# A change to a kernel

A Trainium2 kernel in raw Bass. Each change is traced through the code before it is run; then its result is given, and at the end why.

## The inputs

The reference program's inputs, by name, type and shape:

~~~text
x: float32 [16, 512, 512]
ctx_1024: float32 [16, 512, 512]
mask_Bx1xSxS2_fk1: float32 [16, 1, 512, 512]
L0_xattn_Wq: float32 [512, 1024]
L0_xattn_bq: float32 [1024]
L0_xattn_Wk: float32 [512, 1024]
L0_xattn_bk: float32 [1024]
L0_xattn_Wv: float32 [512, 1024]
L0_xattn_bv: float32 [1024]
L0_xattn_Wo: float32 [1024, 512]
L0_xattn_bo: float32 [512]
L0_xattn_gamma: float32 [512]
L0_xattn_beta: float32 [512]
~~~

## The kernel

This version passes the check below. Parts that the changes do not touch are left out, as marked.

~~~python
from contextlib import ExitStack
import concourse.bass as bass
from concourse import mybir
F32 = mybir.dt.float32
F32R = mybir.dt.float32r
ALU = mybir.AluOpType
ACT = mybir.ActivationFunctionType
P = 128
B, S, D = 16, 512, 512
H, DH = 16, 64
GROUPS = 2
GH = H // GROUPS
GW = GH * DH
PAIRS = GH // 2
QT, KT, DT = S // P, S // P, D // P
SCORE_SCALE = 1.0 / 8.0
LN_EPS = 1e-05
# ... lines 18 to 30 stand in the diff
    return [(name[0], int(name[1]), part) for part in parts]
SCHEDULE = [
    (some("O0", 0, 1, 2) + some("O1", 0, 1, 2) + some("O2", 0) + some("O0", 3) + some("O1", 3) + some("O2", 1),
# ... lines 34 to 43 left out
PARTS = {}
for _slot, (_parts, _counts) in enumerate(SCHEDULE):
    assert sum(_counts) == len(_parts)
    for _step, _count in enumerate(_counts):
        PARTS[_slot, _step], _parts = _parts[:_count], _parts[_count:]
LN_STEPS = {
    (1, 4): ("stats", 0), (1, 6): ("stats", 1), (2, 0): ("aggregate", 0), (2, 1): ("stats", 2), (2, 2): ("aggregate", 1),
# ... lines 51 to 64 stand in the diff
        def sb(name, shape, dt=F32):
            return ctx.enter_context(nc.sbuf_tensor(name, shape, dt))
        def ps(name, shape):
            return ctx.enter_context(nc.psum_tensor(name, shape, F32))
        def sem(name):
            return ctx.enter_context(nc.semaphore(name))
        partial = nc.dram_tensor("partial", (B, S, D), F32, kind="Internal").ap()
        w_hi = {w: sb(f"w{w}_hi", [P, DT, GW], F32R) for w in "qkv"}
        w_lo = {w: sb(f"w{w}_lo", [P, DT, GW], F32R) for w in "qkv"}
        w_hi["o"] = sb("wo_hi", [P, PAIRS, D], F32R)
        w_lo["o"] = sb("wo_lo", [P, PAIRS, D], F32R)
# ... lines 76 to 79 left out
        mask_sb = sb("mask_sb", [P, QT, S])
        acc = sb("acc", [P, QT, D])
        raw = sb("raw", [P, RAW_SLOTS, D])
        probs = sb("probs", [P, 2, QT, S])
        pT_hi = sb("pT_hi", [P, KT, S], F32R)
        pT_lo = sb("pT_lo", [P, KT, S], F32R)
        ctxT_hi = sb("ctxT_hi", [P, PAIRS, S], F32R)
        ctxT_lo = sb("ctxT_lo", [P, PAIRS, S], F32R)
        ctxT = sb("ctxT", [P, S])
        gamma_b, beta_b, bo_b = sb("gamma_b", [P, D]), sb("beta_b", [P, D]), sb("bo_b", [P, D])
        ident = sb("ident", [P, P])
# ... lines 91 to 96 stand in the diff
        score_ps = ps("score_ps", [P, SCORE_BANKS, S])
# ... lines 98 to 107 stand in the diff
        acc_in = [sem(f"acc_in{q}") for q in range(QT)]
        stored = [sem(f"stored{q}") for q in range(QT)]
# ... lines 110 to 119 stand in the diff
        max_negated = sem("max_negated")
        exp_done = sem("exp_done")
# ... lines 122 to 131 left out
        out_ready = sem("out_ready")
        acc_added = sem("acc_added")
# ... lines 134 to 138 left out
        centered = sem("centered")
        normed = sem("normed")
# ... lines 141 to 176 stand in the diff
            view = v_sb[:, tile, :].rearrange("p (j a e) -> p j a e", a=4, e=DH)
            return view[:, :, 1:3, :] if half else view[:, :, 0:4:3, :]
# ... lines 179 to 189 stand in the diff
                src, t = (x, j) if j < QT else (c, j - QT)
# ... lines 191 to 197 stand in the diff
            def load_mask(n, b, q):
                if not (isinstance(n, int) and n == 0):
                    sp.wait_ge(masked, (n * GH - 1) * QT + q + 1 + SCORE_BANKS)
                sp.dma_start(mask_sb[:, q, :], mask[b, 0, q * P:(q + 1) * P, :]).then_inc(mask_in[q], DMA)
            def load_acc(g, it, b, q):
                if not (isinstance(it, int) and it == 0):
                    sp.wait_ge(stored[q], it * DMA)
                src = (x, partial)[g]
                sp.dma_start(acc[:, q, :], src[b, q * P:(q + 1) * P, :]).then_inc(acc_in[q], DMA)
            def store(g, it, b, q):
                if g == 0:
                    sp.wait_ge(acc_added, out_no(it, q))
                else:
# ... lines 211 to 267 stand in the diff
        def _(pe):
            def three_products(bank, lhs, rhs, tile, is_first, is_last):
                nc.tensor.matmul(bank, lhs(0, tile), rhs(0, tile), start=is_first, stop=False)
                nc.tensor.matmul(bank, lhs(1, tile), rhs(0, tile), start=False, stop=False)
                return nc.tensor.matmul(bank, lhs(0, tile), rhs(1, tile), start=False, stop=is_last)
            def fill(n, kind, k, part, free):
# ... lines 274 to 279 stand in the diff
                    pe.wait_ge(raw_in[j % RAW_SLOTS], (n * (ROW_TILES // RAW_SLOTS) + j // RAW_SLOTS + 1) * DMA)
                    for t in range(DT):
                        mm = nc.tensor.transpose(bank[:, t * P:(t + 1) * P], raw[:, j % RAW_SLOTS, t * P:(t + 1) * P],
                                                 ident[:, :])
# ... lines 284 to 296 stand in the diff
                    if is_last:
                        mm.then_inc(v_ready, 1)
                else:
                    if k == 0:
                        pe.wait_ge(ctx_split, n * PAIRS + part + 1)
                    mm = three_products(bank, lambda a, t: (ctxT_hi, ctxT_lo)[a][:, t, k * P:(k + 1) * P],
                                        lambda r, t: (w_hi, w_lo)[r]["o"][:, t, :], part, is_first, is_last)
                    if is_last:
                        mm.then_inc(out_ready, 1)
# ... lines 306 to 312 stand in the diff
                qs = q_stack[:, par, ab, q * P:(q + 1) * P]
                nc.tensor.matmul(bank, qs, k_twice[:, par, ab, 0, :], start=True, stop=False)
                nc.tensor.matmul(bank, qs, k_twice[:, par, ab, 1, :], start=False, stop=True).then_inc(s_ready, 1)
            def transposes(it, h, t):
                if t == 0:
                    pe.wait_ge(p_ready, (it * GH + h + 1) * QT)
                pe.wait_ge(pT_split, (it * GH + h) * KT + t + 1)
                for q in range(QT):
                    mm = nc.tensor.transpose(pT_ps[:, t % PT_BANKS, q * P:(q + 1) * P],
                                             probs[:, h % 2, q, t * P:(t + 1) * P], ident[:, :])
# ... lines 323 to 329 stand in the diff
                v = v_sb[:, t, h * P:(h + 1) * P]
                nc.tensor.matmul(ctx_ps[:, :], v, pT_hi[:, t, :], start=(t == 0), stop=False)
                mm = nc.tensor.matmul(ctx_ps[:, :], v, pT_lo[:, t, :], start=False, stop=(t == KT - 1))
# ... lines 333 to 358 stand in the diff
                    for step in range(8):
                        if step < 4:
# ... lines 361 to 386 stand in the diff
                    nc.scalar.activation(columns_of(kind, 0, k), bank.rearrange("p (t s) -> p t s", t=DT),
                                         ACT.Copy).then_inc(tile_hi, 1)
                elif kind == "V":
                    act.wait_ge(v_ready, n * KT + k + 1)
# ... lines 391 to 406 stand in the diff
                    nc.scalar.activation(probs[:, h % 2, q, :], probs[:, h % 2, q, :], ACT.Exp,
                                         bias=neg_max[:, h % 2, q:q + 1],
                                         accum_out=row_sum[:, h % 2, q:q + 1]).then_inc(exp_done, 1)
            def transposed_hi(it, h, t):
                act.wait_ge(t_ready, (it * GH + h) * KT + t + 1)
                nc.scalar.activation(pT_hi[:, t, :], pT_ps[:, t % PT_BANKS, :], ACT.Copy).then_inc(pT_hi_done, 1)
            def cross(it, h):
                act.wait_ge(pv_ready, it * GH + h + 1)
                if h % 2 == 0 and not (isinstance(it, int) and it == 0 and h == 0):
# ... lines 416 to 436 stand in the diff
                            transposed_hi(it, slot, step)
# ... lines 438 to 456 stand in the diff
                if h == 0:
                    dve.wait_ge(mask_in[q], (n + 1) * DMA)
                wait_alone(dve, s_ready, (n * GH + h) * QT + q + 1)
                nc.vector.tensor_tensor_reduce(
                    out=probs[:, h % 2, q, :], in0=score_ps[:, q % SCORE_BANKS, :], in1=mask_sb[:, q, :],
                    scale=SCORE_SCALE, scalar=-3.0e38, op0=ALU.mult, op1=ALU.max,
                    accum_out=row_max[:, h % 2, q:q + 1]).then_inc(masked, 1)
            def invert_sums(n, h, half):
                dve.wait_ge(exp_done, (n * GH + h) * QT + 2 * half + 2)
                cols = slice(2 * half, 2 * half + 2)
                nc.vector.reciprocal(inv_sum[:, h % 2, cols], row_sum[:, h % 2, cols]).then_inc(sum_inverted, 1)
            def transposed_lo(it, h, t):
# ... lines 469 to 505 stand in the diff
                n = it - B
                if operation == "stats":
                    dve.wait_ge(acc_added, out_no(it, q))
                    nc.vector.bn_stats(stats[:, q, :], acc[:, q, :]).then_inc(stats_done, 1)
                elif operation == "aggregate":
                    wait_alone(dve, stats_done, n * QT + q + 1)
                    nc.vector.bn_aggr(moments[:, q, :], stats[:, q, :]).then_inc(moments_done, 1)
                elif operation == "center":
                    dve.wait_ge(moments_done, n * QT + q + 1)
                    nc.vector.scalar_tensor_tensor(
                        out=acc[:, q, :], in0=acc[:, q, :], scalar=moments[:, q, 0:1], in1=gamma_b[:, :],
                        op0=ALU.subtract, op1=ALU.mult).then_inc(centered, 1)
                else:
                    dve.wait_ge(rstd_done, n + 1)
                    dve.wait_ge(centered, n * QT + q + 1)
# ... lines 521 to 572 stand in the diff
            nc.gpsimd.memset(eps4[:, :], LN_EPS).then_inc(consts_set, 1)
            nc.gpsimd.memset(half4[:, :], -0.5).then_inc(consts_set, 1)
            pool.wait_ge(consts_set, 3)
            nc.gpsimd.affine_select(out=ident[:, :], in_=ident[:, :], compare_op=ALU.not_equal, fill=1.0, base=0,
                                    pattern=[[-1, P]], channel_multiplier=1).then_inc(consts_set, 1)
            def negate_max(n, h, half):
                wait_alone(pool, masked, (n * GH + h) * QT + 2 * half + 2 + SCORE_BANKS)
                cols = slice(2 * half, 2 * half + 2)
                nc.gpsimd.tensor_scalar(neg_max[:, h % 2, cols], row_max[:, h % 2, cols], -1.0, 1.0, ALU.mult,
                                        ALU.mult).then_inc(max_negated, 1)
            def normalize(n, h, half):
                wait_alone(pool, sum_inverted, (n * GH + h) * 2 + half + 1)
                for q in (2 * half, 2 * half + 1):
                    nc.gpsimd.tensor_scalar(probs[:, h % 2, q, :], probs[:, h % 2, q, :], inv_sum[:, h % 2, q:q + 1],
                                            1.0, ALU.mult, ALU.mult).then_inc(p_ready, 1)
            def split_context(it, p):
                i = it * PAIRS + p + 1
                if p == 0 and not (isinstance(it, int) and it == 0):
                    pool.wait_ge(out_ready, out_no(it - 1, QT - 1))
                wait_alone(pool, ctx_added, it * GH + 2 * p + 2 + CTX_BANKS)
                nc.gpsimd.tensor_scalar(ctxT_hi[:, p, :], ctxT[:, :], 1.0, 1.0, ALU.mult,
                                        ALU.mult).then_inc(ctx_hi_done, 1)
                pool.wait_ge(ctx_hi_done, i)
                nc.gpsimd.tensor_tensor(ctxT_lo[:, p, :], ctxT[:, :], ctxT_hi[:, p, :],
                                        ALU.subtract).then_inc(ctx_split, 1)
            def add_bo(it, q):
                pool.wait_ge(acc_in[q], (it + 1) * DMA)
                nc.gpsimd.tensor_tensor(acc[:, q, :], acc[:, q, :], bo_b[:, :], ALU.add).then_inc(bo_added, 1)
            def inverse_deviation(it):
                n = it - B
                pool.wait_ge(moments_done, (n + 1) * QT)
# ... lines 604 to 640 stand in the diff
    import numpy as _np
    import concourse.bacc as _bacc
# ... lines 643 to 650 left out
    args.append(nc.dram_tensor("out_0", (B, S, D), F32, kind="ExternalOutput").ap())
# ... lines 652 to 654 left out
~~~

## The check

Each version is built for the chip and then run in the instruction-level simulator with its race detector on. The run must end, and the outputs must be finite and agree with the reference within bounds. A version can fail by a data race, a semaphore race, a deadlock, NaN or inf, wrong values, a read of memory that it has not written, or a refusal by the build. The simulator fills memory that was never written with NaN and refuses most reads of bytes that still belong to an earlier tile. The race detector takes semaphore waits and drains, with what follows from them, as order. Queue order serves between TensorE's matmuls and transposes, except in the row-tile case below; on another engine it does not order a compute instruction's write after an earlier compute instruction's read, whatever the distance. It also counts as data races, when nothing orders them, two engines on one PSUM bank and 32-partition quadrant, reads included; two matmuls from different row tiles of one tiling mode into one bank and quadrant; and two Pool instructions in which different Q7 cores both read or both write the same 16 partitions, the cores being counted from each operand's start partition. A wait on an engine's compute instruction covers its earlier compute instructions. Most reads of SBUF or PSUM bytes last written under another tensor's name are refused, padding included.

## Change 1, to the kernel above

~~~diff
--- before.py
+++ after.py
@@ -18,13 +18,14 @@
 RAW_SLOTS = 4
 ROW_TILES = QT + KT
 SPLIT_TILES = ROW_TILES + KT
+LAST = GROUPS * B - 1
 DMA = 16
 SCORE_BANKS, PT_BANKS, CTX_BANKS = 2, 2, 1
 FILL_PARTS = {"Q": DT, "K": DT, "V": DT, "O": PAIRS, "X": 1, "C": 1}
 FILL_BANKS = 3
 FILL_BANK = dict(zip(
     "O0 O1 O2 Q2 K2 O3 Q3 X0 K3 X1 X2 X3 C0 C1 Q0 C2 C3 K0 V0 Q1 K1 V1 V2 V3".split(),
-    (2, 1, 0, 2, 1, 0, 2, 1, 0, 2, 1, 0, 2, 1, 0, 1, 2, 1, 0, 2, 1, 2, 1, 0)))
+    (1, 2, 0, 2, 1, 0, 2, 1, 0, 2, 1, 0, 2, 1, 0, 2, 1, 2, 0, 1, 2, 1, 2, 0)))
 def whole(*names):
     return [(name[0], int(name[1]), part) for name in names for part in range(FILL_PARTS[name[0]])]
 def some(name, *parts):
@@ -51,14 +52,22 @@
     (2, 5): ("center", 0), (2, 6): ("stats", 3), (2, 7): ("center", 1), (3, 0): ("aggregate", 2),
     (3, 1): ("aggregate", 3), (5, 5): ("center", 2), (5, 6): ("center", 3),
     (7, 0): ("scale", 0), (7, 1): ("scale", 1), (7, 2): ("scale", 2), (7, 3): ("scale", 3)}
-PROLOGUE_FILLS = [("X", t) for t in range(QT)] + [("C", t) for t in range(KT)] + \
-    [("Q", 0), ("K", 0), ("Q", 1), ("K", 1)] + [("V", t) for t in range(KT)]
+PROLOGUE_FILLS = [("X", t) for t in range(QT)] + [("Q", 0), ("Q", 1)] + [("C", t) for t in range(KT)] + \
+    [("K", 0), ("K", 1)] + [("V", t) for t in range(KT)]
 def is_ahead(kind, k):
     return kind in "XCV" or (kind in "KQ" and k < 2)
-def parts_of(slot, step, first, last):
-    return [p for p in PARTS[slot, step] if not (p[0] == "O" and first) and not (is_ahead(p[0], p[1]) and last)]
-def fills(slot, step, first, last):
-    return [(kind, k) for kind, k, part in parts_of(slot, step, first, last) if part == FILL_PARTS[kind] - 1]
+def parts_of(slot, step, start, end):
+    return [p for p in PARTS[slot, step] if not (p[0] == "O" and start) and not (is_ahead(p[0], p[1]) and end)]
+def fills(slot, step, start, end):
+    return [(kind, k) for kind, k, part in parts_of(slot, step, start, end) if part == FILL_PARTS[kind] - 1]
+WEIGHT_ORDER = ("qkvo", "vqko")
+WEIGHTS_AT = {(1, 7): ("v", 0), (2, 5): ("v", 1), (3, 0): ("q", 0), (3, 5): ("q", 1), (4, 0): ("k", 0), (4, 5): ("k", 1)}
+OUT_WEIGHTS_AT = {(4, 4): ("o", 0), (5, 4): ("o", 1)}
+def weights_at(g, slot, step, first, last):
+    table = WEIGHTS_AT if last and g < GROUPS - 1 else OUT_WEIGHTS_AT if first and g > 0 else {}
+    return [table[slot, step]] if (slot, step) in table else []
+def weight_no(g, w, half):
+    return 8 * g + 2 * WEIGHT_ORDER[g].index(w) + half + 1
 def cross_attention(nc, x, c, mask, wq, bq, wk, bk, wv, bv, wo, bo, gamma, beta, out):
     ctx = ExitStack()
     with ctx:
@@ -91,6 +100,7 @@
         bias_col = {n: sb(f"b{n}_col", [P, GROUPS * PAIRS]) for n in "qkv"}
         row_max, neg_max = sb("row_max", [P, 2, QT]), sb("neg_max", [P, 2, QT])
         row_sum, inv_sum = sb("row_sum", [P, 2, QT]), sb("inv_sum", [P, 2, QT])
+        w_stage = sb("w_stage", [P, DT // 2, GW])
         stats, moments = sb("stats", [P, QT, 6]), sb("moments", [P, QT, 2])
         eps4, half4 = sb("eps4", [P, QT]), sb("half4", [P, QT])
         var_eps, rstd = sb("var_eps", [P, QT]), sb("rstd", [P, QT])
@@ -98,10 +108,11 @@
         pT_ps = ps("pT_ps", [P, PT_BANKS, S])
         ctx_ps = ps("ctx_ps", [P, S])
         fill_ps = ps("fill_ps", [P, FILL_BANKS, S])
-        consts_in = sem("consts_in")
+        bias_in = sem("bias_in")
+        rows_in = sem("rows_in")
         consts_set = sem("consts_set")
-        w_in = {w: sem(f"w_in_{w}") for w in "qkvo"}
-        w_hi_done = sem("w_hi_done")
+        w_in = sem("w_in")
+        w_rounded = sem("w_rounded")
         w_split = sem("w_split")
         raw_in = [sem(f"raw_in{r}") for r in range(RAW_SLOTS)]
         mask_in = [sem(f"mask_in{q}") for q in range(QT)]
@@ -110,10 +121,10 @@
         x_ready = sem("x_ready")
         v_ready = sem("v_ready")
         tile_hi = sem("tile_hi")
-        tile_split = sem("tile_split")
-        qk_ready = sem("qk_ready")
-        qk_hi = sem("qk_hi")
-        qk_lo = sem("qk_lo")
+        tile_lo = sem("tile_lo")
+        qk_ready = {w: sem(f"{w}_ready") for w in "QK"}
+        qk_hi = {w: sem(f"{w}_hi") for w in "QK"}
+        qk_lo = {w: sem(f"{w}_lo") for w in "QK"}
         k_dup = [[sem(f"k_dup{i}{a}") for a in "ab"] for i in range(2)]
         s_ready = sem("s_ready")
         masked = sem("masked")
@@ -141,36 +152,43 @@
         waits_passed = sem("waits_passed")
         def tile_no(n, kind, k):
             return n * SPLIT_TILES + "XCV".index(kind) * KT + k + 1
-        def qk_no(n, kind, p):
-            return n * 2 * PAIRS + 2 * p + (kind == "K") + 1
+        def pair_no(n, p):
+            return n * PAIRS + p + 1
         def out_no(n, q):
             return n * QT + q + 1
         def fill_read(n, kind, k):
             if kind in "XCV":
-                return tile_split, tile_no(n, kind, k)
+                return tile_lo, tile_no(n, kind, k)
             if kind in "KQ":
-                return qk_lo, qk_no(n, kind, k)
+                return qk_lo[kind], pair_no(n, k)
             return acc_added, out_no(n, k)
         def batch_of(it, kind, k):
             if kind == "O":
                 return it - 1
             return it + 1 if is_ahead(kind, k) else it
-        def batches(eng, prologue, body, epilogue):
+        def weight_stage(g, w, half):
+            if g == 0 and w in "qkv":
+                quarter = (2 * "qkv".index(w) + half) % 4
+                return probs[:, quarter // 2, 2 * (quarter % 2):2 * (quarter % 2) + 2, :]
+            return w_stage[:, :, :]
+        def group_of(g, kind, k, first, last):
+            if kind == "O":
+                return g - first
+            return g + (is_ahead(kind, k) and last)
+        def batches(eng, body):
             for g in range(GROUPS):
-                prologue(g)
                 body(g, 0, True, False)
                 with eng.Fori(1, B - 1) as b:
                     body(g, b, False, False)
                 body(g, B - 1, False, True)
-                epilogue(g)
         def wait_alone(eng, semaphore, value):
             eng.wait_ge(semaphore, value)
             if not isinstance(value, int):
                 eng.sem_inc(waits_passed, 1)
-        def head_at(it, h, last):
+        def head_at(it, h):
             if h < GH:
                 return it, h
-            return (None, None) if last else (it + 1, h - GH)
+            return (None, None) if isinstance(it, int) and it == LAST else (it + 1, h - GH)
         def columns_of(kind, half, tile):
             return xT[kind.lower()][half][:, :, tile * P:(tile + 1) * P]
         def v_part(tile, half):
@@ -179,11 +197,6 @@
         block = ctx.enter_context(nc.Block())
         @block.sync
         def _(sp):
-            for n, vec in (("q", bq), ("k", bk), ("v", bv)):
-                with nc.allow_non_contiguous_dma(reason="once, 1024 values to columns"):
-                    sp.dma_start(bias_col[n][:, :], vec.rearrange("(j p) -> p j", p=P)).then_inc(consts_in, DMA)
-            for dst, vec in ((gamma_b, gamma), (beta_b, beta), (bo_b, bo)):
-                sp.dma_start(dst[:, :], vec.partition_broadcast(P)).then_inc(consts_in, DMA)
             def load_raw(n, b, j):
                 if not (isinstance(n, int) and n * ROW_TILES + j < RAW_SLOTS):
                     sp.wait_ge(x_ready, n * ROW_TILES + j - RAW_SLOTS + 1)
@@ -191,7 +204,7 @@
                 sp.dma_start(raw[:, j % RAW_SLOTS, :], src[b, t * P:(t + 1) * P, :]).then_inc(
                     raw_in[j % RAW_SLOTS], DMA)
             def duplicate_keys(n, p):
-                sp.wait_ge(qk_lo, qk_no(n, "K", p))
+                sp.wait_ge(qk_lo["K"], pair_no(n, p))
                 for ab, (a, z) in ((0, (slice(0, DH), slice(DH, P))), (1, (slice(DH, P), slice(0, DH)))):
                     sp.dma_start(k_twice[z, p % 2, ab, :, :].bitcast(F32),
                                   k_twice[a, p % 2, ab, :, :].bitcast(F32)).then_inc(k_dup[p % 2][ab], DMA)
@@ -211,57 +224,80 @@
                     sp.wait_ge(normed, (it - B) * QT + q + 1)
                 dst = (partial, out)[g]
                 sp.dma_start(dst[b, q * P:(q + 1) * P, :], acc[:, q, :]).then_inc(stored[q], DMA)
-            def prologue(g):
-                if g:
-                    sp.wait_ge(out_ready, out_no(g * B - 1, QT - 1))
+            def load_weight(g, w, half):
+                no = weight_no(g, w, half)
+                if g == 0 and w == "v":
+                    sp.wait_ge(w_split, no - 4)
+                elif g > 0 or w == "o":
+                    sp.wait_ge(w_split, no - 1)
                 cols = slice(g * GW, (g + 1) * GW)
-                for i, (w, mat) in enumerate((("q", wq), ("k", wk), ("v", wv), ("o", wo))):
-                    if i >= 2:
-                        sp.wait_ge(w_split, 4 * g + i - 1)
-                    src = mat[cols, :].rearrange("(j p) n -> p j n", p=P) if w == "o" else \
-                        mat[:, cols].rearrange("(j p) n -> p j n", p=P)
-                    sp.dma_start(probs[:, i % 2, :, :], src).then_inc(w_in[w], DMA)
-                    if i < 2:
-                        for j in range(4 * i, 4 * i + 4):
-                            if i == 0:
-                                load_raw(g * B, 0, j)
-                for j in range(RAW_SLOTS, ROW_TILES):
-                    load_raw(g * B, 0, j)
+                src = wo[cols, :] if w == "o" else {"q": wq, "k": wk, "v": wv}[w][:, cols]
+                src = src.rearrange("(j p) n -> p j n", p=P)[:, 2 * half:2 * half + 2, :]
+                sp.dma_start(weight_stage(g, w, half), src).then_inc(w_in, DMA)
+            def prologue():
+                for j in range(QT):
+                    load_raw(0, 0, j)
+                load_weight(0, "q", 0)
+                load_weight(0, "q", 1)
+                load_weight(0, "k", 0)
+                load_weight(0, "k", 1)
+                for j in range(QT, ROW_TILES):
+                    load_raw(0, 0, j)
+                load_weight(0, "v", 0)
+                load_weight(0, "v", 1)
                 for q in range(QT):
-                    load_mask(g * B, 0, q)
-                duplicate_keys(g * B, 0)
-                duplicate_keys(g * B, 1)
+                    load_mask(0, 0, q)
+                load_weight(0, "o", 0)
+                load_weight(0, "o", 1)
+                duplicate_keys(0, 0)
+                duplicate_keys(0, 1)
+                for dst, vec in ((bo_b, bo), (gamma_b, gamma), (beta_b, beta)):
+                    sp.dma_start(dst[:, :], vec.partition_broadcast(P)).then_inc(rows_in, DMA)
             def body(g, b, first, last):
                 it = b + g * B
+                start, end = g == 0 and first, g == GROUPS - 1 and last
+                next_b = 0 if last else b + 1
+                new_weights = last and not end
                 def renew_acc():
-                    if not first:
+                    if not start:
                         for q in range(QT):
-                            store(g, it - 1, b - 1, q)
+                            store(g - first, it - 1, B - 1 if first else b - 1, q)
                     for q in range(QT):
                         load_acc(g, it, b, q)
-                if not last:
+                if not end:
                     for j in range(RAW_SLOTS):
-                        load_raw(it + 1, b + 1, j)
+                        load_raw(it + 1, next_b, j)
                 duplicate_keys(it, 2)
                 if g == 0:
                     renew_acc()
-                if not last:
+                if new_weights:
+                    for half in range(2):
+                        load_weight(g + 1, "v", half)
+                    load_weight(g + 1, "q", 0)
+                if not end:
                     for j in range(RAW_SLOTS, RAW_SLOTS + 2):
-                        load_raw(it + 1, b + 1, j)
+                        load_raw(it + 1, next_b, j)
                 duplicate_keys(it, 3)
-                if not last:
+                if not end:
                     for j in range(RAW_SLOTS + 2, ROW_TILES):
-                        load_raw(it + 1, b + 1, j)
+                        load_raw(it + 1, next_b, j)
+                if new_weights:
+                    for w, half in (("q", 1), ("k", 0), ("k", 1)):
+                        load_weight(g + 1, w, half)
+                if first and g > 0:
+                    for half in range(2):
+                        load_weight(g, "o", half)
+                if not end:
                     duplicate_keys(it + 1, 0)
                     for q in range(QT):
-                        load_mask(it + 1, b + 1, q)
+                        load_mask(it + 1, next_b, q)
                     duplicate_keys(it + 1, 1)
                 if g == 1:
                     renew_acc()
-            def epilogue(g):
-                for q in range(QT):
-                    store(g, g * B + B - 1, B - 1, q)
-            batches(sp, prologue, body, epilogue)
+            prologue()
+            batches(sp, body)
+            for q in range(QT):
+                store(GROUPS - 1, LAST, B - 1, q)
             for q in range(QT):
                 sp.wait_ge(stored[q], GROUPS * B * DMA)
         @block.tensor
@@ -274,6 +310,8 @@
                 is_first, is_last = part == 0, part == FILL_PARTS[kind] - 1
                 if is_first and free is not None:
                     pe.wait_ge(*free)
+                if kind in "QKVO" and k == 0 and is_first and isinstance(n, int):
+                    pe.wait_ge(w_split, weight_no(n // B, kind.lower(), 1))
                 bank = fill_ps[:, FILL_BANK[f"{kind}{k}"], :]
                 if kind in "XC":
                     j = k if kind == "X" else QT + k
@@ -284,13 +322,13 @@
                     mm.then_inc(x_ready, 1)
                 elif kind in "KQ":
                     if k == 0 and is_first:
-                        pe.wait_ge(tile_split, tile_no(n, "X", QT - 1) if kind == "Q" else tile_no(n, "C", KT - 1))
+                        pe.wait_ge(tile_lo, tile_no(n, "X" if kind == "Q" else "C", KT - 1))
                     w = kind.lower()
                     act = xT["x" if kind == "Q" else "c"]
                     mm = three_products(bank, lambda a, t: (w_hi, w_lo)[a][w][:, t, k * P:(k + 1) * P],
                                         lambda r, t: act[r][:, t, :], part, is_first, is_last)
                     if is_last:
-                        mm.then_inc(qk_ready, 1)
+                        mm.then_inc(qk_ready[kind], 1)
                 elif kind == "V":
                     mm = three_products(bank, lambda a, t: xT["c"][a][:, t, k * P:(k + 1) * P],
                                         lambda r, t: (w_hi, w_lo)[r]["v"][:, t, :], part, is_first, is_last)
@@ -306,7 +344,7 @@
             def scores(n, h, q):
                 par, ab = (h // 2) % 2, h % 2
                 if q == 0:
-                    pe.wait_ge(qk_lo, qk_no(n, "K", h // 2))
+                    pe.wait_ge(qk_lo["Q"], pair_no(n, h // 2))
                     pe.wait_ge(k_dup[par][ab], (n * 2 + h // 4 + 1) * DMA)
                 pe.wait_ge(masked, (n * GH + h) * QT + q + 1)
                 bank = score_ps[:, q % SCORE_BANKS, :]
@@ -323,7 +361,7 @@
                 mm.then_inc(t_ready, 1)
             def values(it, h, t):
                 if h == 0 and t == 0:
-                    pe.wait_ge(tile_split, tile_no(it, "V", KT - 1))
+                    pe.wait_ge(tile_lo, tile_no(it, "V", KT - 1))
                 if t == 0:
                     pe.wait_ge(ctx_added, it * GH + h + 1)
                 pe.wait_ge(pT_split, (it * GH + h) * KT + t + 1 + PT_BANKS)
@@ -333,26 +371,19 @@
                 if t == KT - 1:
                     mm.then_inc(pv_ready, 1)
             users = {}
-            def prologue(g):
-                n = g * B
-                if g == 0:
-                    pe.wait_ge(consts_set, 4)
-                users.clear()
+            def prologue():
+                pe.wait_ge(consts_set, 4)
                 for kind, k in PROLOGUE_FILLS:
                     bank = FILL_BANK[f"{kind}{k}"]
-                    free = users.get(bank)
-                    if free is None and g:
-                        free = (acc_added, out_no(n - 1, QT - 1))
-                    if (kind, k) == ("Q", 0):
-                        pe.wait_ge(w_split, 4 * g + 4)
                     for part in range(FILL_PARTS[kind]):
-                        fill(n, kind, k, part, free)
-                    users[bank] = fill_read(n, kind, k)
+                        fill(0, kind, k, part, users.get(bank))
+                    users[bank] = fill_read(0, kind, k)
                 for h in range(2):
                     for q in range(QT):
-                        scores(n, h, q)
+                        scores(0, h, q)
             def body(g, b, first, last):
                 it = b + g * B
+                start, end = g == 0 and first, g == GROUPS - 1 and last
                 users.clear()
                 users.update((FILL_BANK[f"V{t}"], fill_read(it, "V", t)) for t in range(KT))
                 for slot in range(GH):
@@ -361,26 +392,31 @@
                             transposes(it, slot, step)
                         else:
                             values(it, slot, step - 4)
-                            n, h = head_at(it, slot + 2, last)
+                            n, h = head_at(it, slot + 2)
                             if n is not None:
                                 scores(n, h, step - 4)
-                        for kind, k, part in parts_of(slot, step, first, last):
+                        for kind, k, part in parts_of(slot, step, start, end):
                             n = batch_of(it, kind, k)
                             bank = FILL_BANK[f"{kind}{k}"]
                             fill(n, kind, k, part, users[bank])
                             if part == FILL_PARTS[kind] - 1:
                                 users[bank] = fill_read(n, kind, k)
-            def epilogue(g):
-                it = g * B + B - 1
-                for q in range(QT):
-                    bank = FILL_BANK[f"O{q}"]
-                    for part in range(FILL_PARTS["O"]):
-                        fill(it, "O", q, part, users[bank])
-                    users[bank] = fill_read(it, "O", q)
-            batches(pe, prologue, body, epilogue)
+            prologue()
+            batches(pe, body)
+            for q in range(QT):
+                bank = FILL_BANK[f"O{q}"]
+                for part in range(FILL_PARTS["O"]):
+                    fill(LAST, "O", q, part, users[bank])
+                users[bank] = fill_read(LAST, "O", q)
         @block.scalar
         def _(act):
-            def evacuate(n, kind, k):
+            def round_weight(g, w, half):
+                act.wait_ge(w_in, weight_no(g, w, half) * DMA)
+                if g > 0 and w == "o" and half == 0:
+                    act.wait_ge(out_ready, out_no(g * B - 1, QT - 1))
+                nc.scalar.activation(w_hi[w][:, 2 * half:2 * half + 2, :], weight_stage(g, w, half),
+                                     ACT.Copy).then_inc(w_rounded, 1)
+            def evacuate(g, n, kind, k):
                 bank = fill_ps[:, FILL_BANK[f"{kind}{k}"], :]
                 if kind in "XC":
                     act.wait_ge(x_ready, n * ROW_TILES + (k if kind == "X" else QT + k) + 1)
@@ -391,16 +427,13 @@
                     nc.scalar.activation(v_part(k, 0), bank.rearrange("p (j a e) -> p j a e", a=2, e=DH),
                                          ACT.Copy).then_inc(tile_hi, 1)
                 elif kind in "KQ":
-                    act.wait_ge(qk_ready, qk_no(n, kind, k))
+                    act.wait_ge(qk_ready[kind], pair_no(n, k))
+                    col = g * PAIRS + k
                     for ab, part in ((0, slice(0, DH)), (1, slice(DH, P))):
                         dst = k_twice[part, k % 2, ab, 0, :] if kind == "K" else q_stack[part, k % 2, ab, :]
                         last = nc.scalar.activation(dst, bank[part, :], ACT.Identity,
-                                                    bias=bias_of(kind, n, k)[part, :])
-                    last.then_inc(qk_hi, 1)
-            group = [0]
-            def bias_of(kind, n, k):
-                col = group[0] * PAIRS + k
-                return bias_col[kind.lower()][:, col:col + 1]
+                                                    bias=bias_col[kind.lower()][part, col:col + 1])
+                    last.then_inc(qk_hi[kind], 1)
             def exponentials(n, h, half):
                 act.wait_ge(max_negated, (n * GH + h) * 2 + half + 1)
                 for q in (2 * half, 2 * half + 1):
@@ -416,21 +449,25 @@
                     act.wait_ge(ctx_split, it * PAIRS + h // 2)
                 dst, src = (slice(0, DH), slice(DH, P)) if h % 2 == 0 else (slice(DH, P), slice(0, DH))
                 nc.scalar.activation(ctxT[dst, :], ctx_ps[src, :], ACT.Copy).then_inc(ctx_crossed, 1)
-            def prologue(g):
-                group[0] = g
-                if g == 0:
-                    act.wait_ge(consts_in, 6 * DMA)
-                n = g * B
-                for i, w in enumerate("qkvo"):
-                    act.wait_ge(w_in[w], (g + 1) * DMA)
-                    nc.scalar.activation(w_hi[w][:, :, :], probs[:, i % 2, :, :], ACT.Copy).then_inc(w_hi_done, 1)
+            def prologue():
+                for n, vec in (("q", bq), ("k", bk), ("v", bv)):
+                    with nc.allow_non_contiguous_dma(reason="once, 1024 values to columns"):
+                        act.dma_start(bias_col[n][:, :], vec.rearrange("(j p) -> p j", p=P)).then_inc(bias_in, DMA)
                 for kind, k in PROLOGUE_FILLS:
-                    evacuate(n, kind, k)
-                exponentials(n, 0, 0)
-                exponentials(n, 0, 1)
-                exponentials(n, 1, 0)
+                    if k == 0 and kind in "QKV":
+                        for half in range(2):
+                            round_weight(0, kind.lower(), half)
+                    if (kind, k) == ("Q", 0):
+                        act.wait_ge(bias_in, 3 * DMA)
+                    evacuate(0, 0, kind, k)
+                exponentials(0, 0, 0)
+                exponentials(0, 0, 1)
+                exponentials(0, 1, 0)
+                for half in range(2):
+                    round_weight(0, "o", half)
             def body(g, b, first, last):
                 it = b + g * B
+                start, end = g == 0 and first, g == GROUPS - 1 and last
                 for slot in range(GH):
                     for step in range(8):
                         if step < 4:
@@ -438,19 +475,26 @@
                         if step == 0 and slot > 0:
                             cross(it, slot - 1)
                         for at, ahead, half in ((1, 1, 1), (7, 2, 0)):
-                            n, h = head_at(it, slot + ahead, last)
+                            n, h = head_at(it, slot + ahead)
                             if step == at and n is not None:
                                 exponentials(n, h, half)
-                        for kind, k in fills(slot, step, first, last):
-                            evacuate(batch_of(it, kind, k), kind, k)
+                        for kind, k in fills(slot, step, start, end):
+                            evacuate(group_of(g, kind, k, first, last), batch_of(it, kind, k), kind, k)
+                        for w, half in weights_at(g, slot, step, first, last):
+                            round_weight(g + last, w, half)
                 cross(it, GH - 1)
-            batches(act, prologue, body, lambda g: None)
+            prologue()
+            batches(act, body)
         @block.vector
         def _(dve):
             nc.vector.sem_inc(masked, SCORE_BANKS)
             nc.vector.sem_inc(pT_split, PT_BANKS)
             nc.vector.sem_inc(ctx_added, CTX_BANKS)
-            group = [0]
+            def split_weight(g, w, half):
+                dve.wait_ge(w_rounded, weight_no(g, w, half))
+                part = slice(2 * half, 2 * half + 2)
+                nc.vector.tensor_tensor(w_lo[w][:, part, :], weight_stage(g, w, half), w_hi[w][:, part, :],
+                                        ALU.subtract).then_inc(w_split, 1)
             def is_late(step, kind):
                 return step == 0 or (4 <= step < 7 and kind in "QKO")
             def mask_and_max(n, h, q):
@@ -469,37 +513,37 @@
                 dve.wait_ge(pT_hi_done, (it * GH + h) * KT + t + 1)
                 nc.vector.tensor_tensor(pT_lo[:, t, :], pT_ps[:, t % PT_BANKS, :], pT_hi[:, t, :],
                                         ALU.subtract).then_inc(pT_split, 1)
-            def add_context(it, h):
+            def add_context(g, it, h):
                 dve.wait_ge(ctx_crossed, it * GH + h + 1)
                 part = slice(0, DH) if h % 2 == 0 else slice(DH, P)
-                col = group[0] * PAIRS + h // 2
+                col = g * PAIRS + h // 2
                 nc.vector.scalar_tensor_tensor(
                     out=ctxT[part, :], in0=ctx_ps[part, :], scalar=bias_col["v"][part, col:col + 1],
                     in1=ctxT[part, :], op0=ALU.add, op1=ALU.add).then_inc(ctx_added, 1)
-            def evacuate(n, kind, k):
+            def evacuate(g, n, kind, k):
                 bank = fill_ps[:, FILL_BANK[f"{kind}{k}"], :]
                 if kind in "KQ":
-                    dve.wait_ge(qk_hi, qk_no(n, kind, k))
-                    col = group[0] * PAIRS + k
+                    dve.wait_ge(qk_hi[kind], pair_no(n, k))
+                    col = g * PAIRS + k
                     for ab, part, other in ((0, slice(0, DH), slice(DH, P)), (1, slice(DH, P), slice(0, DH))):
                         hi = k_twice[part, k % 2, ab, 0, :] if kind == "K" else q_stack[part, k % 2, ab, :]
                         lo = k_twice[part, k % 2, ab, 1, :] if kind == "K" else q_stack[other, k % 2, ab, :]
                         last = nc.vector.scalar_tensor_tensor(
                             out=lo, in0=bank[part, :], scalar=bias_col[kind.lower()][part, col:col + 1], in1=hi,
                             op0=ALU.add, op1=ALU.subtract)
-                    last.then_inc(qk_lo, 1)
+                    last.then_inc(qk_lo[kind], 1)
                 elif kind in "XC":
                     dve.wait_ge(tile_hi, tile_no(n, kind, k))
                     nc.vector.tensor_tensor(columns_of(kind, 1, k), bank.rearrange("p (t s) -> p t s", t=DT),
-                                            columns_of(kind, 0, k), ALU.subtract).then_inc(tile_split, 1)
+                                            columns_of(kind, 0, k), ALU.subtract).then_inc(tile_lo, 1)
                 elif kind == "V":
                     dve.wait_ge(tile_hi, tile_no(n, kind, k))
                     nc.vector.tensor_tensor(v_part(k, 1), bank.rearrange("p (j a e) -> p j a e", a=2, e=DH),
-                                            v_part(k, 0), ALU.subtract).then_inc(tile_split, 1)
+                                            v_part(k, 0), ALU.subtract).then_inc(tile_lo, 1)
                 elif kind == "O":
                     dve.wait_ge(out_ready, out_no(n, k))
                     dve.wait_ge(acc_in[k], (n + 1) * DMA)
-                    if group[0] == 0:
+                    if g == 0:
                         dve.wait_ge(bo_added, n * QT + k + 1)
                     nc.vector.tensor_tensor(acc[:, k, :], bank, acc[:, k, :], ALU.add).then_inc(acc_added, 1)
             def layer_norm(it, operation, q):
@@ -521,52 +565,53 @@
                     nc.vector.scalar_tensor_tensor(
                         out=acc[:, q, :], in0=acc[:, q, :], scalar=rstd[:, q:q + 1], in1=beta_b[:, :],
                         op0=ALU.mult, op1=ALU.add).then_inc(normed, 1)
-            def prologue(g):
-                group[0] = g
-                if g == 0:
-                    dve.wait_ge(consts_in, 6 * DMA)
-                n = g * B
-                for i, w in enumerate("qkvo"):
-                    dve.wait_ge(w_hi_done, 4 * g + i + 1)
-                    nc.vector.tensor_tensor(w_lo[w][:, :, :], probs[:, i % 2, :, :], w_hi[w][:, :, :],
-                                            ALU.subtract).then_inc(w_split, 1)
+            def prologue():
                 for kind, k in PROLOGUE_FILLS:
-                    evacuate(n, kind, k)
+                    if k == 0 and kind in "QKV":
+                        for half in range(2):
+                            split_weight(0, kind.lower(), half)
+                    if (kind, k) == ("Q", 0):
+                        dve.wait_ge(bias_in, 3 * DMA)
+                    evacuate(0, 0, kind, k)
                 for h in range(2):
                     for q in range(QT):
-                        mask_and_max(n, h, q)
+                        mask_and_max(0, h, q)
                     if h == 0:
-                        invert_sums(n, 0, 0)
-                        invert_sums(n, 0, 1)
+                        invert_sums(0, 0, 0)
+                        invert_sums(0, 0, 1)
+                for half in range(2):
+                    split_weight(0, "o", half)
+                dve.wait_ge(rows_in, 3 * DMA)
             def body(g, b, first, last):
                 it = b + g * B
+                start, end = g == 0 and first, g == GROUPS - 1 and last
                 for slot in range(GH):
                     for step in range(8):
-                        ended = [f for at in (step - 1, step) if at >= 0 for f in fills(slot, at, first, last)
+                        ended = [f for at in (step - 1, step) if at >= 0 for f in fills(slot, at, start, end)
                                  if (at < step) == is_late(at, f[0])]
                         if step < 4:
                             transposed_lo(it, slot, step)
-                        elif head_at(it, slot + 2, last)[0] is not None:
-                            mask_and_max(*head_at(it, slot + 2, last), step - 4)
+                        elif head_at(it, slot + 2)[0] is not None:
+                            mask_and_max(*head_at(it, slot + 2), step - 4)
                         if step == 1 and slot > 0:
-                            add_context(it, slot - 1)
-                        n, h = head_at(it, slot + 1, last)
+                            add_context(g, it, slot - 1)
+                        n, h = head_at(it, slot + 1)
                         if n is not None and step in (1, 3):
                             invert_sums(n, h, (step - 1) // 2)
                         for kind, k in ended:
-                            evacuate(batch_of(it, kind, k), kind, k)
+                            evacuate(group_of(g, kind, k, first, last), batch_of(it, kind, k), kind, k)
+                        for w, half in weights_at(g, slot, step, first, last):
+                            split_weight(g + last, w, half)
                         if g == 1 and not first and (slot, step) in LN_STEPS:
                             layer_norm(it - 1, *LN_STEPS[slot, step])
-                add_context(it, GH - 1)
-            def epilogue(g):
-                it = g * B + B - 1
+                add_context(g, it, GH - 1)
+            prologue()
+            batches(dve, body)
+            for q in range(QT):
+                evacuate(GROUPS - 1, LAST, "O", q)
+            for operation in ("stats", "aggregate", "center", "scale"):
                 for q in range(QT):
-                    evacuate(it, "O", q)
-                if g == 1:
-                    for operation in ("stats", "aggregate", "center", "scale"):
-                        for q in range(QT):
-                            layer_norm(it, operation, q)
-            batches(dve, prologue, body, epilogue)
+                    layer_norm(LAST, operation, q)
         @block.gpsimd
         def _(pool):
             nc.gpsimd.memset(ident[:, :], 0.0).then_inc(consts_set, 1)
@@ -604,37 +649,35 @@
                 nc.gpsimd.tensor_tensor(var_eps[:, :], moments[:, :, 1], eps4[:, :], ALU.add).then_inc(eps_added, 1)
                 pool.wait_ge(eps_added, n + 1)
                 nc.gpsimd.tensor_tensor(rstd[:, :], var_eps[:, :], half4[:, :], ALU.pow).then_inc(rstd_done, 1)
-            def prologue(g):
-                if g == 0:
-                    pool.wait_ge(consts_in, 6 * DMA)
-                n = g * B
+            def prologue():
                 for half in range(2):
-                    negate_max(n, 0, half)
+                    negate_max(0, 0, half)
                 for half in range(2):
-                    normalize(n, 0, half)
-                negate_max(n, 1, 0)
+                    normalize(0, 0, half)
+                negate_max(0, 1, 0)
+                pool.wait_ge(rows_in, 3 * DMA)
             def body(g, b, first, last):
                 it = b + g * B
+                start, end = g == 0 and first, g == GROUPS - 1 and last
                 for slot in range(GH):
                     for step in range(8):
                         for at, ahead, work, half in ((0, 1, negate_max, 1), (2, 1, normalize, 0),
                                                       (4, 1, normalize, 1), (6, 2, negate_max, 0)):
-                            n, h = head_at(it, slot + ahead, last)
+                            n, h = head_at(it, slot + ahead)
                             if step == at and n is not None:
                                 work(n, h, half)
-                        if slot == 0 and step == 0 and not first:
+                        if slot == 0 and step == 0 and not start:
                             split_context(it - 1, PAIRS - 1)
                         if slot in (2, 4, 6) and step == 2:
                             split_context(it, slot // 2 - 1)
-                        if g == 0 and slot in (5, 6) and step in (0, 4):
-                            add_bo(it, (slot - 5) * 2 + step // 4)
+                        if g == 0 and slot >= 4 and step == 0:
+                            add_bo(it, slot - 4)
                         if g == 1 and not first and slot == 4 and step == 0:
                             inverse_deviation(it - 1)
-            def epilogue(g):
-                split_context(g * B + B - 1, PAIRS - 1)
-                if g == 1:
-                    inverse_deviation(g * B + B - 1)
-            batches(pool, prologue, body, epilogue)
+            prologue()
+            batches(pool, body)
+            split_context(LAST, PAIRS - 1)
+            inverse_deviation(LAST)
 _INS = ['x', 'ctx_1024', 'mask_Bx1xSxS2_fk1', 'L0_xattn_Wq', 'L0_xattn_bq', 'L0_xattn_Wk', 'L0_xattn_bk',
         'L0_xattn_Wv', 'L0_xattn_bv', 'L0_xattn_Wo', 'L0_xattn_bo', 'L0_xattn_gamma', 'L0_xattn_beta']
 def kernel(**inputs):
~~~

### Trace

1. The diff, hunk by hunk.
 - Constants: `LAST = 31`, and `FILL_BANK` is remapped over the three banks of `fill_ps`.
 - `PROLOGUE_FILLS` runs X0-3, Q0, Q1, C0-3, K0, K1, V0-3. `parts_of` and `fills` take `start, end`. `WEIGHTS_AT`, `OUT_WEIGHTS_AT` and `weight_no` are new.
 - New SBUF tensor `w_stage` [128, 2, 512] fp32, 4 KiB per partition.
 - Semaphores: `consts_in` becomes `bias_in` and `rows_in`; four `w_in` become one; `w_hi_done` becomes `w_rounded`; `tile_split` becomes `tile_lo`; `qk_*` are divided by Q and K.
 - Helpers: `pair_no`, `weight_stage` (quarters of `probs`, or `w_stage`), `group_of`, `head_at`, and `batches` without a per-group prologue and epilogue.
 - SP: constant loads move, `load_weight` handles halves, one prologue, and the body crosses the group boundary.
 - PE: a `w_split` wait in `fill`, and one prologue.
 - ACT: `round_weight`, and the bias DMAs are issued from ACT.
 - DVE: `split_weight`, with the "o" halves at the end of the prologue.
 - Pool: waits `rows_in`; `add_bo` moves to slots 4-7.

2. Weight numbering. `weight_no(g, w, half)` is `8 * g + 2 * WEIGHT_ORDER[g].index(w) + half + 1`. For g=0 the order "qkvo" gives q 1,2; k 3,4; v 5,6; o 7,8. For g=1 the order "vqko" gives v 9,10; q 11,12; k 13,14; o 15,16. The table for the last batch of group 0 runs v0, v1, q0, q1, k0, k1, and `OUT_WEIGHTS_AT` then o0, o1. The numbers agree with the rounding order.

3. Staging quarters for g=0. `(2 * "qkv".index(w) + half) % 4` gives q 0,1; k 2,3; v 0,1. So v overwrites the q quarters. `sp.wait_ge(w_split, no - 4)` gives 1 for v0 and 2 for v1, and those counts are the DVE subtractions that last read quarters 0 and 1. ACT's read precedes them through `w_rounded`. The reuse closes.

4. Are counts on the single `w_in` sound? The SP prologue issues q0, q1, k0 and k1 with no wait between, since neither branch of `load_weight` applies to them. Each does `.then_inc(w_in, DMA)`. ACT waits `act.wait_ge(w_in, weight_no(g, w, half) * DMA)`, 16 for q0. The Trainium skill's DMA page says that a DMA's engines finish independently, and that two DMAs in flight on one semaphore can let a wait pass before the first has landed. So 16 can include increments of q1 or k0. This is a semaphore hazard at q0, open whenever the later halves are in flight. It is possible rather than forced: with completion in order the numbers come out right. `bias_in` and `rows_in` are waited only at their totals, 3*16, so those two are sound.

5. SP prologue run by hand. X rows: `load_raw(0, 0, j)`, j=0..3, no wait. Then q0, q1, k0, k1. Then j=4..7, waiting `x_ready` 1..4, which PE gives after transposing X0..X3; PE needs only `consts_set` 4 and `raw_in`. These pass. Then v0 and v1 wait `w_split` 1 and 2. DVE reaches those at ("Q", 0) after evacuating X0-3, and ACT rounds q there once `w_in` reaches 16 and 32. These pass. The masks for batch 0 have no wait.

6. Next SP has `load_weight(0, "o", 0)`: no=7, and `elif g > 0 or w == "o"` gives `sp.wait_ge(w_split, no - 1)`, value 6. Six splits are q, k and v, which DVE makes before evacuating V0. PE's path to that point is X, Q0, Q1, C, K0, K1. Bank reuse waits on `tile_lo` and `qk_lo`, which DVE evacuations raise. K needs `w_split` 4, available. Nothing on this path needs a key duplicate. Value 6 is reached, and o0 is issued into `w_stage`.

7. `load_weight(0, "o", 1)`: no=8, so SP waits `w_split` >= 7. `w_stage` holds one half only, so the wait protects it. Who makes increment 7? It is `split_weight(0, "o", 0)`. In the DVE prologue that stands after the loop
 `for h in range(2): for q in range(QT): mask_and_max(0, h, q)`
 and after both `invert_sums`. Does that loop finish without SP?

8. `mask_and_max(0, 0, 0)` does `wait_alone(dve, s_ready, 1)`. PE raises `s_ready` only in `scores`. `scores(0, 0, 0)` does `pe.wait_ge(k_dup[par][ab], (n * 2 + h // 4 + 1) * DMA)`, that is `k_dup[0][0]` >= 16. The only increment of `k_dup` is in `duplicate_keys`, issued by SP. In the SP prologue the order is
 `load_weight(0, "o", 0)`, `load_weight(0, "o", 1)`, `duplicate_keys(0, 0)`, `duplicate_keys(0, 1)`.
 So the first duplicate stands behind the wait for `w_split` 7.

9. The circle: SP waits for `w_split` 7; DVE would give it after its wait for `s_ready` 1; PE would give that after `k_dup[0][0]` 16; SP would give that after the wait it stands on. Could another increment break it? The initial credits are `sem_inc` on `masked`, `pT_split` and `ctx_added` only; none is on `w_split`, `s_ready` or `k_dup`. The splits before the masks number q 2, k 2 and v 2, exactly 6. A parallel circle passes through ACT: `round_weight(0, "o", 0)` stands after `exponentials(0, 0, 0)`, which needs `max_negated`, which needs `masked`, which needs `s_ready`. No timing avoids it.

10. Was this absent before the change? There SP waited for `w_split` 2 before loading "o" and then issued the duplicates, while DVE split all four weights before any fill. The new half-by-half staging adds the extra wait, and the DVE order puts the split after the scores.

11. The remaining places, briefly. `w_stage` adds 4 KiB; the total cannot be formed because some allocations are left out. ACT and DVE both read SBUF for the weights, which is legal for `activation` Copy and `tensor_tensor`. Inside the body, the group crossing puts `duplicate_keys(it + 1, 0)` after the weight loads. At g=1, first batch, "o" is loaded before `duplicate_keys(it + 1, 0)`, but its splits are at (4, 4) and (5, 4) of the running batch, not behind the next batch's scores, which come at slot 6. In the last batch of group 0, k1 waits for `w_split` 13, made at (4, 0), and K0 of the next group stands later. These show no second circle.

12. Weighing. The shared `w_in` of step 4 is a real hazard and is met earlier in program order, but it depends on completion order and on how the checker treats several increments on one semaphore. The circle of steps 7-9 holds on every schedule, and no instruction of the batch body's first head can run. The forecast is that the run stops in the prologue with SP, PE, ACT, DVE and Pool all waiting. The alternative is a report of a semaphore race on `w_in`.

Verdict before the run: it deadlocks (chance of passing: 2 in 100).

### Result

The version failed with a semaphore race.

~~~text
SemaphoreRace: Activation (I-5001) waits for semaphore $103 w_in >= 16, which can be met by SP (I-56) (incremented it to 16) and also by SP (I-59) (incremented it to 64): on hardware the wait may pass after either.
~~~

## Trying a fix

Step 4 found it: I-5001 is the first `round_weight` wait, I-56 loads q0 and I-59 k1. Four semaphores separate these loads. The circle of steps 7 to 9 is mended too; later loads move to ACT, since v0 behind `renew_acc` likely makes another circle.

~~~diff
--- before.py
+++ after.py
@@ -67,4 +67,9 @@
     table = WEIGHTS_AT if last and g < GROUPS - 1 else OUT_WEIGHTS_AT if first and g > 0 else {}
     return [table[slot, step]] if (slot, step) in table else []
+LOADS_AT = {(0, 0): ("v", 0), (2, 0): ("v", 1), (2, 6): ("q", 0), (3, 1): ("q", 1), (3, 6): ("k", 0), (4, 1): ("k", 1)}
+OUT_LOADS_AT = {(0, 0): ("o", 0), (4, 5): ("o", 1)}
+def loads_at(g, slot, step, first, last):
+    table = LOADS_AT if last and g < GROUPS - 1 else OUT_LOADS_AT if first and g > 0 else {}
+    return [table[slot, step]] if (slot, step) in table else []
 def weight_no(g, w, half):
     return 8 * g + 2 * WEIGHT_ORDER[g].index(w) + half + 1
@@ -112,5 +117,5 @@
         rows_in = sem("rows_in")
         consts_set = sem("consts_set")
-        w_in = sem("w_in")
+        w_in = [sem(f"w_in{i}") for i in range(4)]
         w_rounded = sem("w_rounded")
         w_split = sem("w_split")
@@ -172,4 +177,14 @@
                 return probs[:, quarter // 2, 2 * (quarter % 2):2 * (quarter % 2) + 2, :]
             return w_stage[:, :, :]
+        def load_weight(eng, g, w, half):
+            no = weight_no(g, w, half)
+            if g == 0 and w == "v":
+                eng.wait_ge(w_split, no - 4)
+            elif g > 0 or w == "o":
+                eng.wait_ge(w_split, no - 1)
+            cols = slice(g * GW, (g + 1) * GW)
+            src = wo[cols, :] if w == "o" else {"q": wq, "k": wk, "v": wv}[w][:, cols]
+            src = src.rearrange("(j p) n -> p j n", p=P)[:, 2 * half:2 * half + 2, :]
+            eng.dma_start(weight_stage(g, w, half), src).then_inc(w_in[(no - 1) % 4], DMA)
         def group_of(g, kind, k, first, last):
             if kind == "O":
@@ -225,31 +240,21 @@
                 dst = (partial, out)[g]
                 sp.dma_start(dst[b, q * P:(q + 1) * P, :], acc[:, q, :]).then_inc(stored[q], DMA)
-            def load_weight(g, w, half):
-                no = weight_no(g, w, half)
-                if g == 0 and w == "v":
-                    sp.wait_ge(w_split, no - 4)
-                elif g > 0 or w == "o":
-                    sp.wait_ge(w_split, no - 1)
-                cols = slice(g * GW, (g + 1) * GW)
-                src = wo[cols, :] if w == "o" else {"q": wq, "k": wk, "v": wv}[w][:, cols]
-                src = src.rearrange("(j p) n -> p j n", p=P)[:, 2 * half:2 * half + 2, :]
-                sp.dma_start(weight_stage(g, w, half), src).then_inc(w_in, DMA)
             def prologue():
                 for j in range(QT):
                     load_raw(0, 0, j)
-                load_weight(0, "q", 0)
-                load_weight(0, "q", 1)
-                load_weight(0, "k", 0)
-                load_weight(0, "k", 1)
+                load_weight(sp, 0, "q", 0)
+                load_weight(sp, 0, "q", 1)
+                load_weight(sp, 0, "k", 0)
+                load_weight(sp, 0, "k", 1)
                 for j in range(QT, ROW_TILES):
                     load_raw(0, 0, j)
-                load_weight(0, "v", 0)
-                load_weight(0, "v", 1)
+                load_weight(sp, 0, "v", 0)
+                load_weight(sp, 0, "v", 1)
                 for q in range(QT):
                     load_mask(0, 0, q)
-                load_weight(0, "o", 0)
-                load_weight(0, "o", 1)
                 duplicate_keys(0, 0)
                 duplicate_keys(0, 1)
+                load_weight(sp, 0, "o", 0)
+                load_weight(sp, 0, "o", 1)
                 for dst, vec in ((bo_b, bo), (gamma_b, gamma), (beta_b, beta)):
                     sp.dma_start(dst[:, :], vec.partition_broadcast(P)).then_inc(rows_in, DMA)
@@ -258,5 +263,4 @@
                 start, end = g == 0 and first, g == GROUPS - 1 and last
                 next_b = 0 if last else b + 1
-                new_weights = last and not end
                 def renew_acc():
                     if not start:
@@ -271,8 +275,4 @@
                 if g == 0:
                     renew_acc()
-                if new_weights:
-                    for half in range(2):
-                        load_weight(g + 1, "v", half)
-                    load_weight(g + 1, "q", 0)
                 if not end:
                     for j in range(RAW_SLOTS, RAW_SLOTS + 2):
@@ -282,10 +282,4 @@
                     for j in range(RAW_SLOTS + 2, ROW_TILES):
                         load_raw(it + 1, next_b, j)
-                if new_weights:
-                    for w, half in (("q", 1), ("k", 0), ("k", 1)):
-                        load_weight(g + 1, w, half)
-                if first and g > 0:
-                    for half in range(2):
-                        load_weight(g, "o", half)
                 if not end:
                     duplicate_keys(it + 1, 0)
@@ -412,5 +406,6 @@
         def _(act):
             def round_weight(g, w, half):
-                act.wait_ge(w_in, weight_no(g, w, half) * DMA)
+                no = weight_no(g, w, half)
+                act.wait_ge(w_in[(no - 1) % 4], ((no - 1) // 4 + 1) * DMA)
                 if g > 0 and w == "o" and half == 0:
                     act.wait_ge(out_ready, out_no(g * B - 1, QT - 1))
@@ -483,4 +478,6 @@
                         for w, half in weights_at(g, slot, step, first, last):
                             round_weight(g + last, w, half)
+                        for w, half in loads_at(g, slot, step, first, last):
+                            load_weight(act, g + last, w, half)
                 cross(it, GH - 1)
             prologue()
~~~

Each of the four semaphores is raised again only after a `w_split` wait that follows ACT's wait on its earlier count. The key duplicates no longer wait for `w_split` 7. Each load on ACT waits only for a split at an earlier step of DVE, so SP's order cannot close a circle there. The risk left is in the left-out schedule: a fill of the old group may still read weights when ACT rounds the new ones. A pass is likelier than not. Chance of passing: 72 in 100.

The patched version passed the check.

The run confirms the patched version in the simulator, though not on a chip. The four semaphores cure the race, and placing both "o" loads behind the key duplicates breaks the prologue circle. Moving the group 1 loads to ACT rests on a guess at the left-out schedule; neither that circle nor this hunk was tested alone. The move gives up SP's issuing of those loads: ACT now waits for `w_split` at fixed steps.

## Why change 1 failed

The rule that decides the case is that, where a wait counts a DMA's increment, an increment which the wait did not count races with it when it is ordered neither after the wait nor after the increments that the wait counted. The increments of q1, k0 and k1 are ordered after neither for the wait on q0. The Trainium skill's DMA page gives the chip's reason: each engine adds its own +1, so increments from later DMAs can fill the count before the first has landed. On hardware ACT could then round bytes of q0 that have not arrived. Before the change, `w_in` held one semaphore per weight.

The trace in hindsight. Step 4 found the cause, and step 12 ranked it below the deadlock. Step 4 called it "possible rather than forced: with completion in order the numbers come out right". That is true of the wrong data; the fault is in step 12, which lets the report depend on completion order too. The check lists a semaphore race as a failure, and four unordered increments behind a wait for the first one's count show one whatever order they complete in. ACT also meets this wait before DVE can reach the `w_split` 7 circle. Step 12 did note that it comes earlier in program order, yet put the hang first.

Step 5 is wrong that PE needs only `consts_set` 4 and `raw_in`: X2 reuses the bank of X0, so PE also waits for `tile_lo` 1, which ACT and DVE give without a further load, and the step's conclusion stands. Step 11 did not follow the load of v0 behind `renew_acc`; whether a second circle lies there rests on the left-out schedule.

The circle of steps 7 to 9 follows from the printed lines, but it was not seen in a run, because the race stopped the version first.

To carry over. When several increments are merged onto one counting semaphore, ask of each wait whether every increment that it does not count is ordered after the wait or after the increments that it counts. If one is ordered after neither and the wait counts a DMA's increment, as with DMA loads in flight together, the wait is a race, and it ranks ahead of a hang that lies later on the same path.
